# A change to a kernel

A Trainium2 kernel in Tile. Each change is traced through the code before it is run; then its result is given, and at the end why.

## The inputs

From the reference program:

~~~python
kernel_name = 'mk_macaron_d1_jaxref_r4_16e6c2'
_drawn_inputs = setup_inputs
def setup_inputs(seed: int=0):
    np.random.seed(seed)
    _w = jnp.asarray
    def _L0_attn_setup():
        import jax, jax.numpy as jnp
        import numpy as np
        B, T, C = (4, 1024, 256)
        H = 16
        LS = 64
        EPS = 1e-06
        def rmsnorm(x, w):
            xf = x.astype(jnp.float32)
            y = xf * jax.lax.rsqrt(jnp.mean(xf * xf, axis=-1, keepdims=True) + EPS)
            return y.astype(x.dtype) * w
        key = jax.random.key(seed)
        k1, k2, k3 = jax.random.split(key, 3)
        x = jax.random.normal(k1, (B, T, C), dtype=jnp.float32)
        w_qkv = jax.random.normal(k2, (C, 3 * C), dtype=jnp.float32) * (1.0 / np.sqrt(C))
        ln_w = jnp.ones((C,), dtype=jnp.float32)
        w_proj = jax.random.normal(k3, (C, C), dtype=jnp.float32) * (1.0 / np.sqrt(C))
        return {'x': x, 'w_qkv': w_qkv, 'ln_w': ln_w, 'w_proj': w_proj}
    _L0_attn_in = _L0_attn_setup()
    def _L0_ffn_setup():
        import jax, jax.numpy as jnp
        import numpy as np
        B, S, H = (4, 512, 256)
        E, K = (8, 2)
        I_R, I_S = (4 * H, 8 * H)
        CAP_FACTOR = 1.25
        SCALE = 1.0
        key = jax.random.key(seed)
        ks = jax.random.split(key, 9)
        std = 0.02
        return {'x': jax.random.normal(ks[0], (B, S, H), jnp.float32), 'router_w': std * jax.random.normal(ks[1], (E, H), jnp.float32), 'rg': std * jax.random.normal(ks[2], (E, H, I_R), jnp.float32), 'ru': std * jax.random.normal(ks[3], (E, H, I_R), jnp.float32), 'rd': std * jax.random.normal(ks[4], (E, I_R, H), jnp.float32), 'sg': std * jax.random.normal(ks[5], (H, I_S), jnp.float32), 'su': std * jax.random.normal(ks[6], (H, I_S), jnp.float32), 'sd': std * jax.random.normal(ks[7], (I_S, H), jnp.float32)}
    _L0_ffn_in = _L0_ffn_setup()
    _d = {'L0_attn_x': _L0_attn_in['x'], 'L0_attn_w_qkv': _L0_attn_in['w_qkv'], 'L0_attn_ln_w': _L0_attn_in['ln_w'], 'L0_attn_w_proj': _L0_attn_in['w_proj'], 'L0_ffn_router_w': _L0_ffn_in['router_w'], 'L0_ffn_rg': _L0_ffn_in['rg'], 'L0_ffn_ru': _L0_ffn_in['ru'], 'L0_ffn_rd': _L0_ffn_in['rd'], 'L0_ffn_sg': _L0_ffn_in['sg'], 'L0_ffn_su': _L0_ffn_in['su'], 'L0_ffn_sd': _L0_ffn_in['sd']}
    _x0 = _d['L0_attn_x']
    _d['L0_attn_x'] = jax.random.normal(jax.random.fold_in(jax.random.key(seed), 1), (2, 2048, 256), dtype=_x0.dtype)
    del _x0
    return _d
def setup_inputs(seed=0):
    import zlib
    import numpy as np
    out = dict(_drawn_inputs(seed))
    spreads = {'L0_attn_ln_w': (1.0, 0.2)}
    factors = {'L0_ffn_router_w': 3.758, 'L0_ffn_rg': 3.293, 'L0_ffn_ru': 3.254, 'L0_ffn_rd': 3.248}
    for name, (base, spread) in spreads.items():
        noise = np.random.default_rng([zlib.crc32(name.encode()), seed]).standard_normal(out[name].shape)
        drawn = base * np.exp(spread * noise) if base else spread * noise
        out[name] = jnp.asarray(drawn.astype(out[name].dtype))
    for name, factor in factors.items():
        out[name] = (out[name] * factor).astype(out[name].dtype)
    return out
~~~

## The kernel

This version passes the check below.

~~~python
from contextlib import ExitStack, nullcontext
import concourse.bass as bass
import concourse.tile as tile
from concourse import mybir
from concourse._compat import with_exitstack
from concourse.masks import make_identity
F32 = mybir.dt.float32
F32R = mybir.dt.float32r
F16 = mybir.dt.float16
BF16 = mybir.dt.bfloat16
I32 = mybir.dt.int32
U32 = mybir.dt.uint32
AF = mybir.ActivationFunctionType
ALU = mybir.AluOpType
AX = mybir.AxisListType
PSUM = bass.MemoryType.PSUM
DRAM = bass.MemoryType.DRAM
P = 128
H = 256
T = 4096
XW = 260
RT = 10
NB = 8
BT = 512
E = 8
CAP = 640
IR = 1024
IS = 2048
LN_EPS = 1e-5
RMS_EPS = 1.1920929e-07
SUBS = ((0, 384), (384, 256))
TERMS = ((0, 0), (0, 1), (1, 0))
class Ring:
    def __init__(self, pool):
        self.x = [pool.tile([P, 2, RT * P], F32R, name=f"ring{i}") for i in range(2)]
        self.pos = 4
        self.segs = []
    def take(self, n, align=1):
        p = -(-self.pos // align) * align
        self.pos = p + n
        seg = {"p": p, "n": n, "free": False}
        self.segs.append(seg)
        return seg
    def may(self, seg, t):
        q = seg["p"] + t % seg["n"] - RT
        return all(s["free"] for s in self.segs if s is not seg and s["p"] <= q < s["p"] + s["n"])
    def col(self, seg, t):
        return (seg["p"] + t % seg["n"]) % RT * P
    def runs(self, seg, t, nt):
        out = []
        while nt:
            c = self.col(seg, t)
            n = min(nt, RT - c // P)
            out.append((c, n))
            t, nt = t + n, nt - n
        return out
class Net:
    def __init__(self, ctx, tc):
        self.tc = tc
        self.nc = nc = tc.nc
        pool = lambda name, bufs, **k: ctx.enter_context(tc.tile_pool(name=name, bufs=bufs, **k))
        self.cst = pool("cst", 1)
        self.wsh = pool("wsh", 1)
        self.tok = pool("tok", 6)
        self.ring = Ring(pool("xt", 1))
        self.sm = pool("sm", 2)
        self.dr = pool("dr", 1, space=DRAM)
        self.ps_gu = pool("ps_gu", 3, space=PSUM)
        self.pend = None
        self.anchor = None
        c = self.cst
        self.ident = c.tile([P, P], F32, name="ident")
        make_identity(nc, self.ident)
        self.tri = c.tile([P, P], BF16, name="tri")
        nc.gpsimd.memset(self.tri, 1.0)
        nc.gpsimd.affine_select(
            out=self.tri, in_=self.tri, pattern=[[1, P]], compare_op=ALU.is_gt,
            fill=0.0, base=0, channel_multiplier=-1)
        self.ones = c.tile([P, P], BF16, name="ones")
        nc.gpsimd.memset(self.ones, 1.0)
        self.iota8 = c.tile([P, E], F32, name="iota8")
        for e in range(E):
            nc.gpsimd.memset(self.iota8[:, e:e + 1], float(e))
        self.mhalf = c.tile([P, 8], F32, name="mhalf")
        nc.gpsimd.memset(self.mhalf, -0.5)
        self.e1 = c.tile([P, 4], F32, name="e1")
        nc.gpsimd.memset(self.e1, 2.718281828459045)
        tk = c.tile([P, 32], I32, name="tk")
        nc.gpsimd.iota(tk, pattern=[[P, 32]], base=0, channel_multiplier=1)
        self.tokid = c.tile([P, 32], F32, name="tokid")
        nc.vector.tensor_copy(self.tokid, tk)
    def phase(self, name, ntok, nout, nx=1):
        ctx = ExitStack()
        tc = self.tc
        pool = lambda n, bufs, **k: ctx.enter_context(
            tc.tile_pool(name=f"{name}_{n}", bufs=bufs, reuse_waits="tile", **k))
        self.ntok = ntok
        self.hp = pool("hp", 2)
        self.xs = pool("xs", nx)
        self.raw = pool("raw", 2)
        self.at = pool("at", 1)
        self.ps_out = pool("po", nout, space=PSUM)
        self.ps_m = pool("pm", 5 - nout, space=PSUM)
        ctx.callback(lambda: self.defer(None))
        return ctx
    def m1(self, shape, dt, name):
        return self.ps_m.tile(shape, dt, name=name, tag="m")
    def defer(self, f):
        p, self.pend = self.pend, f
        if p is not None:
            p()
    def split(self, hi, lo, src, eng="act"):
        nc = self.nc
        if eng == "act":
            nc.scalar.copy(hi, src)
        else:
            nc.vector.tensor_copy(hi, src)
        nc.vector.tensor_tensor(out=lo, in0=src, in1=hi.bitcast(F32), op=ALU.subtract)
    def load_router(self, router_w):
        nc = self.nc
        r = self.raw.tile([E, H], F32, name="rtr", tag="raw2")
        nc.sync.dma_start(out=r, in_=router_w)
        self.rwt = self.cst.tile([P, 2, P], F32R, name="rwt")
        nc.vector.memset(self.rwt.bitcast(F32), 0.0)
        p = self.m1([P, 2, E], F32, "prt")
        for k in range(2):
            nc.tensor.transpose(p[:, k, :], r[:, k * P:(k + 1) * P], self.ident[:E, :E])
        self.split(self.rwt[:, :, 0:E], self.rwt[:, :, E:2 * E], p)
    def load_shared(self, sg, su, sd):
        nc = self.nc
        w = self.wsh
        self.sgu = w.tile([P, 16, 2, 2, 2, P], F32R, name="sgu")
        self.sdw = w.tile([P, 16, 2, H], F32R, name="sdw")
        for c in range(0, 16, 2):
            r = self.raw.tile([P, 2, 2, 2 * P], F32, name=f"rs{c}", tag="raw")
            for i, s in enumerate((sg, su)):
                nc.sync.dma_start(
                    out=r[:, i], in_=s[:, c * P:(c + 2) * P].rearrange("(k p) f -> p k f", p=P))
            for j in range(2):
                src = r[:, :, :, j * P:(j + 1) * P]
                self.split(self.sgu[:, c + j, 0], self.sgu[:, c + j, 1], src)
            r2 = self.raw.tile([P, 2, H], F32, name=f"rd{c}", tag="raw2")
            nc.sync.dma_start(out=r2, in_=sd[c * P:(c + 2) * P].rearrange("(k p) f -> p k f", p=P))
            self.split(self.sdw[:, c:c + 2, 0], self.sdw[:, c:c + 2, 1], r2)
    def stats(self, x, mv, rstd):
        nc = self.nc
        st = self.sm.tile([P, 6], F32, name="st")
        nc.vector.bn_stats(out=st, in_=x)
        nc.vector.bn_aggr(out=mv, in_=st)
        ve = self.sm.tile([P, 1], F32, name="ve")
        nc.vector.tensor_scalar_add(ve, mv[:, 1:2], LN_EPS)
        nc.gpsimd.tensor_tensor(out=rstd, in0=ve, in1=self.mhalf[:, :1], op=ALU.pow)
    def normalize(self, x, X, mv, rstd):
        self.nc.vector.tensor_scalar(
            out=X, in0=x, scalar1=mv[:, 0:1], scalar2=rstd, op0=ALU.subtract, op1=ALU.mult)
    def transpose_split(self, X, hi, lo):
        p = self.m1([P, 2, P], F32, "ptx")
        for k in range(2):
            self.nc.tensor.transpose(p[:, k, :], X[:, k * P:(k + 1) * P], self.ident)
        self.split(hi, lo, p)
    def to_ring(self, X, seg, t):
        c = self.ring.col(seg, t)
        self.transpose_split(X, *[x[:, :, c:c + P] for x in self.ring.x])
    def front_new(self):
        fb = {"X": [None] * 4, "n": 0}
        fb["mv"] = self.sm.tile([P, 4, 2], F32, name="mv")
        fb["rstd"] = self.sm.tile([P, 4], F32, name="rstd")
        return fb
    def route_init(self, n):
        nc = self.nc
        c = self.cst
        R = {"sc": False, "key": f"scatter{n}"}
        R["run"] = c.tile([P, E], BF16, name=f"run{n}")
        nc.gpsimd.memset(R["run"], 0.0)
        R["xg"] = self.dr.tile([E * CAP, XW], F32, name=f"xg{n}")
        R["acc"] = self.dr.tile([T, H], F32, name=f"acc{n}")
        return R
    def logits(self, fb, t0, nt):
        nc = self.nc
        p = self.m1([P, nt, 2 * E], F32, "pl")
        if nt == 1:
            (c, _), = self.ring.runs(fb["seg"], t0, 1)
            for k in range(2):
                for a in range(2):
                    nc.tensor.matmul(
                        p[:, 0, :], lhsT=self.ring.x[a][:, k, c:c + P], rhs=self.rwt[:, k, 0:2 * E],
                        start=(k == 0 and a == 0), stop=(k == 1 and a == 1))
        else:
            pl = self.m1([P, nt * P], F32, "plt")
            n = 0
            for c, m in self.ring.runs(fb["seg"], t0, nt):
                for k in range(2):
                    for a in range(2):
                        nc.tensor.matmul(
                            pl[:, n:n + m * P], lhsT=self.rwt[:, k, :], rhs=self.ring.x[a][:, k, c:c + m * P],
                            start=(k == 0 and a == 0), stop=(k == 1 and a == 1))
                n += m * P
            lt = self.xs.tile([2 * E, BT], F32, name="lt", bufs=1)[:, :n]
            nc.scalar.copy(lt, pl[:2 * E])
            for t in range(nt):
                nc.tensor.transpose(p[:, t, :], lt[:, t * P:(t + 1) * P], self.ident[:2 * E, :2 * E])
        if t0 == 0:
            fb["L"] = self.sm.tile([P, 4, E], F32, name="L")
        L = fb["L"][:, t0:t0 + nt, :]
        nc.vector.tensor_copy(L, p[:, :, 0:E])
        nc.vector.tensor_tensor(out=L, in0=L, in1=p[:, :, E:2 * E], op=ALU.add)
        yield
    def route(self, R, b, fb):
        nc = self.nc
        sm = self.sm
        mv, rstd = fb["mv"], fb["rstd"]
        js = slice(b * 4, b * 4 + 4)
        rs = sm.tile([P, 4], F32, name="rs")
        nc.vector.tensor_tensor(out=rs, in0=rstd, in1=rstd, op=ALU.mult)
        nc.vector.tensor_tensor(out=rs, in0=rs, in1=mv[:, :, 1], op=ALU.mult)
        nc.vector.tensor_scalar_add(rs, rs, RMS_EPS)
        nc.gpsimd.tensor_tensor(out=rs, in0=rs, in1=self.mhalf[:, :4], op=ALU.pow)
        yield
        L = fb["L"]
        nc.vector.tensor_tensor(out=L, in0=L, in1=rs.unsqueeze(2).to_broadcast([P, 4, E]), op=ALU.mult)
        mx = sm.tile([P, 4, E], F32, name="mx")
        ix = sm.tile([P, 4, E], U32, name="ix")
        for t in range(4):
            nc.vector.max(out=mx[:, t, :], in_=L[:, t, :])
            nc.vector.max_index(out=ix[:, t, :], in_max=mx[:, t, :], in_values=L[:, t, :])
        dl = sm.tile([P, 4], F32, name="dl")
        nc.vector.tensor_tensor(out=dl, in0=mx[:, :, 1], in1=mx[:, :, 0], op=ALU.subtract)
        nc.gpsimd.tensor_tensor(out=dl, in0=self.e1, in1=dl, op=ALU.pow)
        ef = sm.tile([P, 4, 2], F32, name="ef")
        nc.vector.tensor_copy(ef, ix[:, :, 0:2])
        yield
        oh = sm.tile([P, 4, 2, E], F32, name="oh")
        nc.vector.tensor_tensor(
            out=oh, in0=ef.unsqueeze(3).to_broadcast([P, 4, 2, E]),
            in1=self.iota8.unsqueeze(1).unsqueeze(1).to_broadcast([P, 4, 2, E]), op=ALU.is_equal)
        M = sm.tile([P, 4, E], BF16, name="M")
        nc.vector.tensor_tensor(out=M, in0=oh[:, :, 0, :], in1=oh[:, :, 1, :], op=ALU.add)
        C = sm.tile([P, 4, E], BF16, name="C")
        nc.vector.tensor_copy(C[:, 0, :], R["run"])
        for t in range(3):
            nc.vector.tensor_tensor(out=C[:, t + 1, :], in0=C[:, t, :], in1=M[:, t, :], op=ALU.add)
        nc.vector.tensor_tensor(out=R["run"], in0=C[:, 3, :], in1=M[:, 3, :], op=ALU.add)
        yield
        pp = self.m1([P, 4, E], F32, "pp")
        nc.tensor.matmul(pp, lhsT=self.tri, rhs=M, start=True, stop=False)
        nc.tensor.matmul(pp, lhsT=self.ones, rhs=C, start=False, stop=True)
        pk = sm.tile([P, 4, 2, E], F32, name="pk")
        nc.vector.tensor_tensor(
            out=pk, in0=oh, in1=pp.unsqueeze(2).to_broadcast([P, 4, 2, E]), op=ALU.mult)
        pos = sm.tile([P, 4, 2], F32, name="pos")
        nc.vector.tensor_reduce(out=pos, in_=pk, axis=AX.X, op=ALU.add)
        yield
        df = sm.tile([P, 4, 2], F32, name="df")
        nc.vector.scalar_tensor_tensor(
            out=df, in0=ef, scalar=float(CAP), in1=pos, op0=ALU.mult, op1=ALU.add)
        nc.vector.tensor_scalar(
            out=pos, in0=pos, scalar1=float(CAP), scalar2=8192.0, op0=ALU.is_ge, op1=ALU.mult)
        nc.vector.tensor_tensor(out=df, in0=df, in1=pos, op=ALU.add)
        di = sm.tile([P, 4, 2], I32, name="di")
        nc.vector.tensor_copy(di, df)
        w1 = sm.tile([P, 4], F32, name="w1")
        nc.vector.tensor_scalar_add(w1, dl, 1.0)
        nc.vector.reciprocal(w1, w1)
        nc.vector.tensor_scalar_mul(w1, w1, 0.5)
        nc.vector.tensor_tensor(out=dl, in0=dl, in1=w1, op=ALU.mult)
        nc.vector.tensor_tensor(out=w1, in0=w1, in1=dl, op=ALU.subtract)
        yield
        for t in range(4):
            with self.tc.issue_after(self.anchor.ins) if self.anchor else nullcontext():
                self.scatter(R, b, fb, t, di, w1, dl, ef)
            yield
    def scatter(self, R, b, fb, t, di, w1, dl, ef):
        nc = self.nc
        if True:
            X = fb["X"][t]
            for c, v in ((0, self.tokid[:, b * 4 + t:b * 4 + t + 1]), (1, w1[:, t:t + 1]), (2, dl[:, t:t + 1]),
                         (3, ef[:, t, 0:1])):
                nc.gpsimd.tensor_copy(X[:, H + c:H + c + 1], v)
            for k in range(2):
                i = nc.gpsimd.indirect_dma_start(
                    out=R["xg"][:, :],
                    out_offset=bass.IndirectOffsetOnAxis(ap=di[:, t, k:k + 1], axis=0),
                    in_=X, in_offset=None, bounds_check=E * CAP - 1, oob_is_err=False).ins
                if R["sc"]:
                    self.tc.declare_no_dep(i, group=R["key"], reason="each scatter writes rows of its own")
                R["sc"] = True
                self.tc.add_to_no_dep_group(R["key"], i)
    def gate_up(self, wc, runs, h, tanh=False):
        nc = self.nc
        n = sum(m for _, m in runs) * P
        ps = []
        for i in range(2):
            p = self.ps_gu.tile([P, n], F32, name="pgu", tag="gu")
            o = 0
            for c, m in runs:
                j = 0
                for k in range(2):
                    for (w, a) in TERMS:
                        nc.tensor.matmul(
                            p[:, o:o + m * P], lhsT=wc[:, w, i, k, :], rhs=self.ring.x[a][:, k, c:c + m * P],
                            start=(j == 0), stop=(j == 5))
                        j += 1
                o += m * P
            ps.append(p)
            if i == 0:
                s = self.hp.tile([P, BT], F32, name="sl", tag="sl")[:, :n]
                if tanh:
                    nc.scalar.activation(s, p, AF.Tanh, scale=0.5)
                    nc.vector.scalar_tensor_tensor(
                        out=s, in0=s, scalar=1.0, in1=p, op0=ALU.add, op1=ALU.mult)
                else:
                    nc.scalar.activation(s, p, AF.Silu)
                yield
        nc.vector.tensor_tensor(out=s, in0=s, in1=ps[1], op=ALU.mult)
        self.split(h[0], h[1], s)
        yield
    def down(self, outs, nt, h, wd, c, nch):
        nc = self.nc
        for t in range(nt):
            o = outs[t // 2][:, (t % 2) * H:(t % 2 + 1) * H]
            for j, (a, w) in enumerate(TERMS):
                nc.tensor.matmul(
                    o, lhsT=h[a][:, t * P:(t + 1) * P], rhs=wd[:, w, :],
                    start=(c == 0 and j == 0 and t % 2 == 0), stop=(c == nch - 1 and j == 2),
                    skip_group_check=True)
    def hbuf(self):
        hh = self.hp.tile([P, self.ntok], F32R, name="hh")
        hl = self.hp.tile([P, self.ntok], F32R, name="hl")
        return hh, hl
    def res_load(self, src, b):
        res = []
        for i in range(2):
            r = self.tok.tile([P, 2, H], F32, name="xr", bufs=2)
            self.nc.sync.dma_start(
                out=r, in_=src[b * BT + i * 2 * P:b * BT + (i + 1) * 2 * P].rearrange("(t p) f -> p t f", p=P))
            res.append(r)
        return res
    def shared(self, b, seg, src, dst, tanh=False, res=None):
        nc = self.nc
        outs = [self.ps_out.tile([P, BT], F32, name="po", tag="po") for _ in range(2)]
        for c in range(16):
            if c == 2 and res is None:
                res = self.res_load(src, b)
            h = self.hbuf()
            yield from self.gate_up(self.sgu[:, c], self.ring.runs(seg, 0, 4), h, tanh)
            def fin(c=c, h=h):
                self.down(outs, 4, h, self.sdw[:, c], c, 16)
                if c < 15:
                    return
                for i in range(2):
                    nc.vector.scalar_tensor_tensor(
                        out=res[i], in0=outs[i].rearrange("p (t f) -> p t f", f=H), scalar=0.25 if tanh else 0.5,
                        in1=res[i], op0=ALU.mult, op1=ALU.add)
                    nc.sync.dma_start(
                        out=dst[b * BT + i * 2 * P:b * BT + (i + 1) * 2 * P].rearrange("(t p) f -> p t f", p=P),
                        in_=res[i])
            self.defer(fin)
            yield
    def expert_load(self, R, e, hold):
        nc = self.nc
        xe = [None] * 5
        hold["id"] = self.sm.tile([P, 5], I32, name="eid")
        hold["w"] = self.sm.tile([P, 5], F32, name="ew")
        for t in range(7):
            if t < 5:
                xe[t] = self.tok.tile([P, XW], F32, name="y")
                nc.sync.dma_start(out=xe[t], in_=R["xg"][e * CAP + t * P:e * CAP + (t + 1) * P])
            if t == 1:
                hold["seg"] = self.ring.take(5, 5)
            if t >= 2:
                x = xe[t - 2]
                self.to_ring(x, hold["seg"], t - 2)
                w = hold["w"][:, t - 2:t - 1]
                nc.gpsimd.tensor_copy(hold["id"][:, t - 2:t - 1], x[:, H:H + 1])
                nc.vector.tensor_scalar(
                    out=w, in0=x[:, H + 3:H + 4], scalar1=float(e), scalar2=x[:, H + 1:H + 2],
                    op0=ALU.is_equal, op1=ALU.mult)
                nc.vector.tensor_tensor(out=w, in0=w, in1=x[:, H + 2:H + 3], op=ALU.add)
            yield
    def experts(self, R, rg, ru, rd, cur, after):
        nc = self.nc
        for e in range(E):
            seg, ids, wts = cur["seg"], cur["id"], cur["w"]
            outs = [self.ps_out.tile([P, BT], F32, name="po", tag="po") for _ in range(3)]
            cur = {}
            nxt = self.expert_load(R, e + 1, cur) if e < E - 1 else after()
            for c in range(8):
                r = self.raw.tile([P, 2, 2, P], F32, name="re", tag="raw")
                for i, s in enumerate((rg, ru)):
                    nc.sync.dma_start(
                        out=r[:, i], in_=s[e, :, c * P:(c + 1) * P].rearrange("(k p) f -> p k f", p=P))
                r2 = self.raw.tile([P, H], F32, name="re2", tag="raw2")
                nc.sync.dma_start(out=r2, in_=rd[e, c * P:(c + 1) * P])
                wc = self.raw.tile([P, 2, 2, 2, P], F32R, name="wc")
                self.split(wc[:, 0], wc[:, 1], r)
                wd = self.raw.tile([P, 2, H], F32R, name="wd")
                self.split(wd[:, 0], wd[:, 1], r2)
                h = self.hbuf()
                for t0, n in SUBS:
                    hs = [a[:, t0:t0 + n] for a in h]
                    for _ in self.gate_up(wc, self.ring.runs(seg, t0 // P, n // P), hs):
                        pass
                def fin(e=e, c=c, h=h, wd=wd, outs=outs, ids=ids, wts=wts):
                    self.down(outs, 5, h, wd, c, 8)
                    if c < 7:
                        return
                    key = R["key"], e
                    for t in range(5):
                        eo = self.raw.tile([P, H], F32, name="eo", bufs=4)
                        o = outs[t // 2][:, (t % 2) * H:(t % 2 + 1) * H]
                        if t % 2:
                            nc.scalar.activation(eo, o, AF.Copy, scale=wts[:, t:t + 1])
                        else:
                            nc.vector.tensor_scalar_mul(eo, o, wts[:, t:t + 1])
                        i = nc.gpsimd.indirect_dma_start(
                            out=R["acc"][:, :], out_offset=bass.IndirectOffsetOnAxis(ap=ids[:, t:t + 1], axis=0),
                            in_=eo, in_offset=None, bounds_check=T - 1, oob_is_err=False, compute_op=ALU.add).ins
                        if t:
                            self.tc.declare_no_dep(i, group=str(key), reason="an expert's tokens are distinct")
                        self.tc.add_to_no_dep_group(str(key), i)
                self.defer(fin)
                next(nxt, None)
            seg["free"] = True
            for _ in nxt:
                pass
    def attn_init(self, w_qkv, ln_w, w_proj):
        nc = self.nc
        a = self.at
        self.wqkv = a.tile([P, 2, 2, 3 * H], F32R, name="wqkv")
        self.wpr = a.tile([P, 2, 2, H], F32R, name="wpr")
        for k in range(2):
            for c0, n in ((0, 2 * H), (2 * H, H)):
                r = a.tile([P, 2 * H], F32, name="rq", tag="q32")[:, :n]
                nc.sync.dma_start(out=r, in_=w_qkv[k * P:(k + 1) * P, c0:c0 + n])
                self.split(self.wqkv[:, 0, k, c0:c0 + n], self.wqkv[:, 1, k, c0:c0 + n], r)
        wp = w_proj.rearrange("(j r c) f -> r j c f", r=2, c=16)
        for k in range(2):
            r = a.tile([P, H], F32, name="rp", tag="yy")
            for j in range(8):
                nc.sync.dma_start(out=r[j * 16:(j + 1) * 16], in_=wp[k, j])
            self.split(self.wpr[:, 0, k], self.wpr[:, 1, k], r)
        self.lnw = a.tile([P, H], F32, name="lnw")
        nc.sync.dma_start(out=self.lnw, in_=ln_w.unsqueeze(0).to_broadcast([P, H]))
        self.id16 = a.tile([P, P], F16, name="id16")
        nc.vector.tensor_copy(self.id16, self.ident)
        self.mask = a.tile([P, 64], F32, name="mask")
        m2 = a.tile([P, 64], F32, name="m2")
        for m, base in ((self.mask, 0), (m2, -64)):
            nc.gpsimd.memset(m, 0.0)
            nc.gpsimd.affine_select(
                out=m, in_=m, pattern=[[-1, 64]], compare_op=ALU.is_ge, fill=-3.0e38,
                base=base, channel_multiplier=1)
        nc.vector.tensor_copy(self.mask[64:P], m2[64:P])
        self.QS = a.tile([P, 8, 2, 2, 4, 16], F16, name="QS")
        nc.gpsimd.memset(self.QS, 0.0)
        self.V2 = []
        for i in range(2):
            v = a.tile([P, 2, 2, 8, 34], F16, name=f"V2{i}")
            nc.gpsimd.memset(v[:, :, 0, :, 32:33], 1.0)
            nc.gpsimd.memset(v[:, :, 1, :, 32:33], 0.0)
            self.V2.append(v)
    def attn_tile(self, R, j, x2, new_fb):
        nc = self.nc
        a = self.at
        y = self.tok.tile([P, H], F32, name="y")
        nc.sync.dma_start(out=y, in_=R["acc"][j * P:(j + 1) * P])
        yield
        yield
        mv = self.sm.tile([P, 2], F32, name="amv")
        rstd = self.sm.tile([P, 1], F32, name="arstd")
        self.stats(y, mv, rstd)
        yield
        X = a.tile([P, H], F32, name="Xa")
        self.normalize(y, X, mv, rstd)
        yield
        V2 = self.V2[j % 2]
        hi = a.tile([P, 2, P], F32R, name="axh")
        lo = a.tile([P, 2, P], F32R, name="axl")
        self.transpose_split(X, hi, lo)
        yield
        yield
        pqk = self.m1([P, 2, H], F32, "pqk")
        self.project(pqk.rearrange("p a b -> p (a b)"), hi, lo, self.wqkv[:, :, :, 0:2 * H])
        ss = self.sm.tile([P, 2], F32, name="ss")
        qk = a.tile([P, 2, H], F32, name="qk", tag="q32")
        for i in range(2):
            nc.scalar.activation(qk[:, i, :], pqk[:, i, :], AF.Square, accum_out=ss[:, i:i + 1])
        nc.vector.tensor_scalar(
            out=ss, in0=ss, scalar1=1.0 / H, scalar2=1e-6, op0=ALU.mult, op1=ALU.add)
        nc.gpsimd.tensor_tensor(out=ss, in0=ss, in1=self.mhalf[:, :2], op=ALU.pow)
        yield
        yield
        for i in range(2):
            nc.vector.scalar_tensor_tensor(
                out=qk[:, i, :], in0=pqk[:, i, :], scalar=ss[:, i:i + 1], in1=self.lnw,
                op0=ALU.mult, op1=ALU.mult)
        for i in range(2):
            if i == 0:
                for r in range(2):
                    src = qk[:, 0, :].rearrange("p (j r c) -> p j r c", r=2, c=16)[:, :, r, :]
                    src = src.unsqueeze(2).to_broadcast([P, 8, 2, 16])
                    s = self.QS[:, :, r, r]
                    nc.scalar.copy(s[:, :, 0:2, :], src)
                    self.anchor = nc.gpsimd.tensor_tensor(
                        out=s[:, :, 2:4, :], in0=src, in1=s[:, :, 0:2, :], op=ALU.subtract)
            else:
                s = a.tile([P, 16, 4, 16], F16, name="ks")
                src = qk[:, 1, :].rearrange("p (h c) -> p h c", c=16).unsqueeze(2).to_broadcast([P, 16, 2, 16])
                nc.scalar.copy(s[:, :, 0::2, :], src)
                self.anchor = nc.gpsimd.tensor_tensor(
                    out=s[:, :, 1::2, :], in0=src, in1=s[:, :, 0::2, :], op=ALU.subtract)
        QT = a.tile([P, 2, 16, 64], F16, name="QT")
        KT = a.tile([P, 8, P], F16, name="KT")
        for g in range(2):
            nc.sync.dma_start_transpose(
                out=QT[:, g], in_=self.QS[g * 64:(g + 1) * 64].rearrange("p j r s a c -> p (j r s a c)"))
        nc.sync.dma_start_transpose(out=KT, in_=s.rearrange("p h a c -> p (h a c)"))
        yield
        pv = self.m1([P, H], F32, "pv")
        self.project(pv, hi, lo, self.wqkv[:, :, :, 2 * H:])
        vs = a.tile([P, 2, H], F16, name="vs")
        nc.scalar.copy(vs[:, 0, :], pv)
        nc.vector.tensor_tensor(out=vs[:, 1, :], in0=pv, in1=vs[:, 0, :], op=ALU.subtract)
        yield
        S = a.tile([P, 16, 64], F32, name="S")
        for g in range(2):
            p = self.m1([P, 8, 64], F32, "psc")
            for jj in range(8):
                nc.tensor.matmul(
                    p[:, jj, :], lhsT=QT[:, g, 2 * jj:2 * jj + 2, :].rearrange("p r q -> p (r q)"),
                    rhs=KT[:, jj, g * 64:(g + 1) * 64], start=True, stop=True)
            nc.vector.tensor_tensor(
                out=S[:, g * 8:(g + 1) * 8, :], in0=p,
                in1=self.mask.unsqueeze(1).to_broadcast([P, 8, 64]), op=ALU.add)
            yield
        mx = self.sm.tile([P, 16], F32, name="amx")
        nc.vector.tensor_reduce(out=mx, in_=S, axis=AX.X, op=ALU.max)
        self.anchor = nc.gpsimd.tensor_tensor(
            out=S, in0=S, in1=mx.unsqueeze(2).to_broadcast([P, 16, 64]), op=ALU.subtract)
        for g in range(2):
            for d in range(2):
                nc.scalar.copy(
                    V2[d * 64:(d + 1) * 64, g, :, :, 0:32],
                    vs[g * 64:(g + 1) * 64].rearrange("p l (j c) -> p l j c", c=32))
        yield
        nc.scalar.activation(S, S, AF.Exp, scale=0.25)
        yield
        e16 = a.tile([P, 16, 2, 64], F16, name="e16")
        nc.scalar.copy(e16[:, :, 0, :], S)
        self.anchor = nc.gpsimd.tensor_tensor(out=e16[:, :, 1, :], in0=S, in1=e16[:, :, 0, :], op=ALU.subtract)
        ET = a.tile([P, 16, P], F16, name="ET")
        nc.sync.dma_start_transpose(out=ET, in_=e16.rearrange("p h l k -> p (h l k)"))
        yield
        yield
        Y = a.tile([P, 2, 8, 16], F32, name="Y", tag="yy")
        for g in range(2):
            py = self.m1([P, 8, 33], F32, "py")
            for jj in range(8):
                for l in range(2):
                    nc.tensor.matmul(
                        py[:, jj, :], lhsT=ET[:, g * 8 + jj, :], rhs=V2[:, g, l, jj, 0:33], start=(l == 0), stop=(l == 1))
            rc = self.sm.tile([P, 8], F32, name="rc")
            nc.vector.reciprocal(rc, py[:, :, 32])
            for r in range(2):
                sl = slice(r * 64, (r + 1) * 64)
                nc.vector.tensor_tensor(
                    out=Y[sl, g], in0=py[sl, :, r * 16:(r + 1) * 16],
                    in1=rc[sl].unsqueeze(2).to_broadcast([64, 8, 16]), op=ALU.mult)
            yield
        p = self.m1([P, 2, 2, 64], F32, "pyt")
        for g in range(2):
            nc.tensor.transpose(
                p[:, g].rearrange("p r q -> p (r q)"), Y[:, g].rearrange("p j c -> p (j c)"), self.ident)
        yt = [a.tile([P, 2, P], F32R, name=f"yt{i}") for i in range(2)]
        self.split(*[t.rearrange("p r (g q) -> p r g q", q=64) for t in yt], p.rearrange("p g r q -> p r g q"))
        yield
        po = self.m1([P, H], F32, "pao")
        self.project(po, yt[0], yt[1], self.wpr)
        nc.vector.tensor_tensor(out=y, in0=po, in1=y, op=ALU.add)
        nc.sync.dma_start(out=x2[j * P:(j + 1) * P], in_=y)
        yield
        yield from self.front_steps(y, j % 4, new_fb)
    def project(self, ps, hi, lo, w):
        i = 0
        for k in range(2):
            for (x, v) in TERMS:
                self.nc.tensor.matmul(
                    ps, lhsT=(hi, lo)[x][:, k, :], rhs=w[:, v, k, :], start=(i == 0), stop=(i == 5))
                i += 1
    def front_steps(self, y, t, new_fb):
        fb = new_fb(t)
        self.stats(y, fb["mv"][:, t, :], fb["rstd"][:, t:t + 1])
        yield
        X = self.xs.tile([P, XW], F32, name="X")
        fb["X"][t] = X
        self.normalize(y, X[:, :H], fb["mv"][:, t, :], fb["rstd"][:, t:t + 1])
        yield
        while not self.ring.may(fb["seg"], t):
            yield "stall"
        self.to_ring(X, fb["seg"], t)
        fb["n"] += 1
        yield
    def load_tile(self, src, b, t):
        y = self.tok.tile([P, H], F32, name="y")
        self.nc.sync.dma_start(out=y, in_=src[b * BT + t * P:b * BT + (t + 1) * P])
        return y
    def block_front(self, src, b, fb):
        for t in range(4):
            y = self.load_tile(src, b, t)
            yield
            yield from self.front_steps(y, t, lambda t: fb)
class Tiles:
    def __init__(self, make, count, gap):
        self.make, self.count, self.gap = make, count, gap
        self.slot = 0
        self.live = []
        self.extra = []
        self.nxt = 0
    def done(self):
        return self.nxt == self.count and not self.live
    def steps(self):
        if self.slot == self.nxt * self.gap and self.nxt < self.count:
            self.live.append(self.make(self.nxt))
            self.nxt += 1
        for g in list(self.extra):
            r = next(g, "end")
            if r == "end":
                self.extra.remove(g)
            elif r != "stall":
                yield
        for g in list(self.live):
            r = next(g, "end")
            if r == "end":
                self.live.remove(g)
            elif r == "stall":
                return
            yield
        self.slot += 1
def run_slots(tiles, until):
    while not until():
        for _ in tiles.steps():
            pass
def drive(main, tiles, rate):
    credit = 0.0
    side = iter(())
    per = 1.0
    left = 0
    steps = []
    for _ in main:
        credit += 1.0
        for _ in range(2):
            if next(side, "end") == "end":
                break
        if credit >= rate:
            for _ in side:
                pass
            credit -= rate
            if not tiles.done():
                side = tiles.steps()
    for _ in side:
        pass
@with_exitstack
def macaron(ctx, tc, x, w_qkv, ln_w, w_proj, router_w, rg, ru, rd, sg, su, sd, out):
    nc = tc.nc
    x = x.rearrange("b s h -> (b s) h")
    out = out.rearrange("b s h -> (b s) h")
    n = Net(ctx, tc)
    R1 = n.route_init(0)
    R2 = n.route_init(1)
    R2["acc"] = out
    x2 = n.dr.tile([T, H], F32, name="x2")
    fbs = {}
    def new_fb(h, b):
        def get(t):
            if t == 0:
                fb = fbs[(h, b)] = n.front_new()
                if h == 1 and b > NA:
                    fb["seg"] = fbs[(1, NA)]["seg"]
                else:
                    fb["seg"] = n.ring.take(1 if h == 1 and b == NA else 4)
            return fbs[(h, b)]
        return get
    def tail(R, h, b, t):
        fb = fbs[(h, b)]
        if h == 1 and b >= NA:
            yield from n.logits(fb, t, 1)
        elif t == 3:
            yield from n.logits(fb, 0, 4)
        if t == 3:
            yield from n.route(R, b, fbs[(h, b)])
    def tile1(j):
        b, t = divmod(j, 4)
        y = n.load_tile(x, b, t)
        yield
        yield
        yield from n.front_steps(y, t, new_fb(1, b))
        yield from tail(R1, 1, b, t)
    def tile2(j):
        b, t = divmod(j, 4)
        yield from n.attn_tile(R1, j, x2, new_fb(2, b))
        yield from tail(R2, 2, b, t)
    def ready(h, b):
        return lambda: (h, b) in fbs and fbs[(h, b)]["n"] == 4
    def plain_front(src, b, key, align=1, seg=None):
        fb = fbs[key] = n.front_new()
        fb["seg"] = seg or n.ring.take(4, align)
        return n.block_front(src, b, fb)
    def all_shared(key, b, src, dst, **k):
        seg = fbs[key]["seg"]
        yield from n.shared(b, seg, src, dst, **k)
        seg["free"] = True
    def fill(R):
        for e in range(E):
            z = n.raw.tile([P, 5, XW], F32, name="zero")
            nc.gpsimd.memset(z, 0.0)
            nc.vector.tensor_scalar_add(z[:, :, H], n.tokid[:, 0:5], float(T + e * CAP))
            nc.sync.dma_start(out=R["xg"][e * CAP:(e + 1) * CAP].rearrange("(t p) f -> p t f", p=P), in_=z)
            yield
    with n.phase("a", BT, 2, 10):
        n.load_router(router_w)
        tiles = Tiles(tile1, 32, GAP_A)
        run_slots(tiles, ready(1, 0))
        n.load_shared(sg, su, sd)
        for _ in fill(R1):
            pass
        for b in range(NA):
            run_slots(tiles, ready(1, b))
            if b == 2:
                tiles.extra.append(fill(R2))
                for i in range(NA, NB):
                    nc.sync.dma_start(out=R1["acc"][i * BT:(i + 1) * BT], in_=x[i * BT:(i + 1) * BT])
            drive(all_shared((1, b), b, x, R1["acc"]), tiles, RATE_A)
        fbs[(1, NA)]["seg"]["free"] = True
        run_slots(tiles, tiles.done)
        cur = {}
        for _ in n.expert_load(R1, 0, cur):
            pass
    with n.phase("b", CAP, 3):
        n.experts(R1, rg, ru, rd, cur, lambda: plain_front(x, NA, (3, NA), 2))
    with n.phase("c", BT, 2, 6):
        n.attn_init(w_qkv, ln_w, w_proj)
        tiles = Tiles(tile2, 32, GAP_C)
        segs = [n.ring.take(4) for _ in range(NA + 1, NB)]
        for b in range(NA, NB):
            if b < NB - 1:
                nxt = plain_front(x, b + 1, (3, b + 1), seg=segs[b - NA])
            run_slots(tiles, ready(3, b))
            if b < NB - 1:
                tiles.extra.append(nxt)
            drive(all_shared((3, b), b, R1["acc"], R1["acc"], tanh=True), tiles, RATE_C)
        for b in range(8):
            run_slots(tiles, ready(2, b))
            drive(all_shared((2, b), b, x2, R2["acc"], tanh=True), tiles, RATE_C)
        run_slots(tiles, tiles.done)
        cur = {}
        for _ in n.expert_load(R2, 0, cur):
            pass
    with n.phase("d", CAP, 3):
        n.experts(R2, rg, ru, rd, cur, lambda: iter(()))
NA = 5
RATE_A = 1.3
GAP_A = 3
RATE_C = 2.2
GAP_C = 5
_INS = ['L0_attn_x', 'L0_attn_w_qkv', 'L0_attn_ln_w', 'L0_attn_w_proj', 'L0_ffn_router_w', 'L0_ffn_rg',
        'L0_ffn_ru', 'L0_ffn_rd', 'L0_ffn_sg', 'L0_ffn_su', 'L0_ffn_sd']
_OUTS = [((2, 2048, 256), 'float32')]
def kernel(**inputs):
    import numpy as _np
    import concourse.bacc as _bacc
    import concourse.tile as _tile
    from concourse import mybir as _mybir
    from concourse.bass_utils import run_bass_kernel_spmd as _run
    nc = _bacc.Bacc("TRN2", target_bir_lowering=False, num_devices=1)
    arrays, args = {}, []
    for name in _INS:
        a = _np.ascontiguousarray(inputs[name])
        arrays[f"in_{name}_dram"] = a
        args.append(nc.dram_tensor(f"in_{name}_dram", a.shape, _mybir.dt.from_np(a.dtype), kind="ExternalInput").ap())
    for i, (shape, dtype) in enumerate(_OUTS):
        dt = _mybir.dt.from_np(_np.dtype(dtype))
        args.append(nc.dram_tensor(f"out_{i}_dram", shape, dt, kind="ExternalOutput").ap())
    with _tile.TileContext(nc, schedule_with_timeline_sim=True) as tc:
        macaron(tc, *args)
    r = _run(nc, [arrays], core_ids=[0])
    got = tuple(r.results[0][f"out_{i}_dram"] for i in range(len(_OUTS)))
    return got[0]
~~~

## The check

Each version is built for the chip and then run in the instruction-level simulator with its race detector on. The run must end, and the outputs must be finite and agree with the reference within bounds. A version can fail by a data race, a semaphore race, a deadlock, NaN or inf, wrong values, a read of memory that it has not written, or a refusal by the build. The simulator fills memory that was never written with NaN and refuses most reads of bytes that still belong to an earlier tile. Tile gives a tile its slot at its first write; tiles of one tag take their slots in the order in which the code first writes them, while other ready work may be reordered; a deadlock over slots is found when the kernel is built.

## Change 1, to the kernel above

~~~diff
--- before.py
+++ after.py
@@ -18,7 +18,8 @@
 P = 128
 H = 256
 T = 4096
-XW = 260
+XW = H + 4
+UP = 2048.0
 RT = 10
 NB = 8
 BT = 512
@@ -61,7 +62,7 @@
         pool = lambda name, bufs, **k: ctx.enter_context(tc.tile_pool(name=name, bufs=bufs, **k))
         self.cst = pool("cst", 1)
         self.wsh = pool("wsh", 1)
-        self.tok = pool("tok", 6)
+        self.tok = pool("tok", YB)
         self.ring = Ring(pool("xt", 1))
         self.sm = pool("sm", 2)
         self.dr = pool("dr", 1, space=DRAM)
@@ -148,19 +149,24 @@
         nc.vector.bn_stats(out=st, in_=x)
         nc.vector.bn_aggr(out=mv, in_=st)
         ve = self.sm.tile([P, 1], F32, name="ve")
-        nc.vector.tensor_scalar_add(ve, mv[:, 1:2], LN_EPS)
+        nc.vector.tensor_scalar(
+            out=ve, in0=mv[:, 1:2], scalar1=LN_EPS, scalar2=1.0 / UP ** 2, op0=ALU.add, op1=ALU.mult)
         nc.gpsimd.tensor_tensor(out=rstd, in0=ve, in1=self.mhalf[:, :1], op=ALU.pow)
-    def normalize(self, x, X, mv, rstd):
-        self.nc.vector.tensor_scalar(
-            out=X, in0=x, scalar1=mv[:, 0:1], scalar2=rstd, op0=ALU.subtract, op1=ALU.mult)
-    def transpose_split(self, X, hi, lo):
-        p = self.m1([P, 2, P], F32, "ptx")
-        for k in range(2):
-            self.nc.tensor.transpose(p[:, k, :], X[:, k * P:(k + 1) * P], self.ident)
-        self.split(hi, lo, p)
-    def to_ring(self, X, seg, t):
-        c = self.ring.col(seg, t)
-        self.transpose_split(X, *[x[:, :, c:c + P] for x in self.ring.x])
+    def planes(self, x, xp, mv, rstd):
+        nc = self.nc
+        z = self.tok.tile([P, H], F32, name="z", bufs=2)
+        nc.vector.tensor_scalar(
+            out=z, in0=x, scalar1=mv[:, 0:1], scalar2=rstd, op0=ALU.subtract, op1=ALU.mult)
+        nc.scalar.mul(xp[:, 0:H], z, 1.0 / UP)
+        nc.vector.scalar_tensor_tensor(
+            out=xp[:, H:2 * H], in0=xp[:, 0:H], scalar=-UP, in1=z, op0=ALU.mult, op1=ALU.add)
+    def turn(self, xp, hi, lo):
+        xt = self.tok.tile([P, 4, P], F16, name="xt", bufs=XTB)
+        self.nc.sync.dma_start_transpose(out=xt, in_=xp[:, 0:2 * H])
+        self.spread(xt, hi, lo)
+    def spread(self, xt, hi, lo):
+        self.nc.gpsimd.tensor_copy(hi, xt[:, 0:2])
+        self.nc.scalar.mul(lo, xt[:, 2:4], 1.0 / UP)
     def front_new(self):
         fb = {"X": [None] * 4, "n": 0}
         fb["mv"] = self.sm.tile([P, 4, 2], F32, name="mv")
@@ -195,10 +201,11 @@
                             pl[:, n:n + m * P], lhsT=self.rwt[:, k, :], rhs=self.ring.x[a][:, k, c:c + m * P],
                             start=(k == 0 and a == 0), stop=(k == 1 and a == 1))
                 n += m * P
-            lt = self.xs.tile([2 * E, BT], F32, name="lt", bufs=1)[:, :n]
-            nc.scalar.copy(lt, pl[:2 * E])
-            for t in range(nt):
-                nc.tensor.transpose(p[:, t, :], lt[:, t * P:(t + 1) * P], self.ident[:2 * E, :2 * E])
+            for h in range(0, nt, 2):
+                lt = self.xs.tile([2 * E, 2 * P], F32, name="lt", bufs=1)
+                nc.scalar.copy(lt, pl[:2 * E, h * P:(h + 2) * P])
+                for t in range(2):
+                    nc.tensor.transpose(p[:, h + t, :], lt[:, t * P:(t + 1) * P], self.ident[:2 * E, :2 * E])
         if t0 == 0:
             fb["L"] = self.sm.tile([P, 4, E], F32, name="L")
         L = fb["L"][:, t0:t0 + nt, :]
@@ -213,7 +220,8 @@
         rs = sm.tile([P, 4], F32, name="rs")
         nc.vector.tensor_tensor(out=rs, in0=rstd, in1=rstd, op=ALU.mult)
         nc.vector.tensor_tensor(out=rs, in0=rs, in1=mv[:, :, 1], op=ALU.mult)
-        nc.vector.tensor_scalar_add(rs, rs, RMS_EPS)
+        nc.vector.tensor_scalar(
+            out=rs, in0=rs, scalar1=1.0 / UP ** 2, scalar2=RMS_EPS, op0=ALU.mult, op1=ALU.add)
         nc.gpsimd.tensor_tensor(out=rs, in0=rs, in1=self.mhalf[:, :4], op=ALU.pow)
         yield
         L = fb["L"]
@@ -273,9 +281,10 @@
         nc = self.nc
         if True:
             X = fb["X"][t]
+            tag = X[:, H:XW]
             for c, v in ((0, self.tokid[:, b * 4 + t:b * 4 + t + 1]), (1, w1[:, t:t + 1]), (2, dl[:, t:t + 1]),
                          (3, ef[:, t, 0:1])):
-                nc.gpsimd.tensor_copy(X[:, H + c:H + c + 1], v)
+                nc.gpsimd.tensor_copy(tag[:, c:c + 1], v)
             for k in range(2):
                 i = nc.gpsimd.indirect_dma_start(
                     out=R["xg"][:, :],
@@ -358,24 +367,24 @@
             yield
     def expert_load(self, R, e, hold):
         nc = self.nc
-        xe = [None] * 5
-        hold["id"] = self.sm.tile([P, 5], I32, name="eid")
-        hold["w"] = self.sm.tile([P, 5], F32, name="ew")
-        for t in range(7):
-            if t < 5:
-                xe[t] = self.tok.tile([P, XW], F32, name="y")
-                nc.sync.dma_start(out=xe[t], in_=R["xg"][e * CAP + t * P:e * CAP + (t + 1) * P])
-            if t == 1:
-                hold["seg"] = self.ring.take(5, 5)
-            if t >= 2:
-                x = xe[t - 2]
-                self.to_ring(x, hold["seg"], t - 2)
-                w = hold["w"][:, t - 2:t - 1]
-                nc.gpsimd.tensor_copy(hold["id"][:, t - 2:t - 1], x[:, H:H + 1])
-                nc.vector.tensor_scalar(
-                    out=w, in0=x[:, H + 3:H + 4], scalar1=float(e), scalar2=x[:, H + 1:H + 2],
-                    op0=ALU.is_equal, op1=ALU.mult)
-                nc.vector.tensor_tensor(out=w, in0=w, in1=x[:, H + 2:H + 3], op=ALU.add)
+        rows = R["xg"][e * CAP:(e + 1) * CAP]
+        xt = self.at.tile([P, 4, CAP], F16, name="xe", tag="S")
+        nc.sync.dma_start_transpose(out=xt, in_=rows[:, 0:H].bitcast(F16))
+        tag = self.sm.tile([P, 5, 4], F32, name="tag")
+        nc.sync.dma_start(out=tag, in_=rows[:, H:XW].rearrange("(t p) f -> p t f", p=P))
+        yield
+        yield
+        ids = hold["id"] = self.sm.tile([P, 5], I32, name="eid")
+        w = hold["w"] = self.sm.tile([P, 5], F32, name="ew")
+        seg = hold["seg"] = self.ring.take(5, 5)
+        nc.gpsimd.tensor_copy(ids, tag[:, :, 0])
+        nc.vector.scalar_tensor_tensor(
+            out=w, in0=tag[:, :, 3], scalar=float(e), in1=tag[:, :, 1], op0=ALU.is_equal, op1=ALU.mult)
+        nc.vector.tensor_tensor(out=w, in0=w, in1=tag[:, :, 2], op=ALU.add)
+        yield
+        for t0, n in SUBS:
+            c = self.ring.col(seg, t0 // P)
+            self.spread(xt[:, :, t0:t0 + n], *[x[:, :, c:c + n] for x in self.ring.x])
             yield
     def experts(self, R, rg, ru, rd, cur, after):
         nc = self.nc
@@ -441,10 +450,8 @@
             self.split(self.wpr[:, 0, k], self.wpr[:, 1, k], r)
         self.lnw = a.tile([P, H], F32, name="lnw")
         nc.sync.dma_start(out=self.lnw, in_=ln_w.unsqueeze(0).to_broadcast([P, H]))
-        self.id16 = a.tile([P, P], F16, name="id16")
-        nc.vector.tensor_copy(self.id16, self.ident)
         self.mask = a.tile([P, 64], F32, name="mask")
-        m2 = a.tile([P, 64], F32, name="m2")
+        m2 = self.sm.tile([P, 64], F32, name="m2", bufs=1)
         for m, base in ((self.mask, 0), (m2, -64)):
             nc.gpsimd.memset(m, 0.0)
             nc.gpsimd.affine_select(
@@ -470,15 +477,14 @@
         rstd = self.sm.tile([P, 1], F32, name="arstd")
         self.stats(y, mv, rstd)
         yield
-        X = a.tile([P, H], F32, name="Xa")
-        self.normalize(y, X, mv, rstd)
+        xa = a.tile([P, 2 * H], F16, name="xa")
+        self.planes(y, xa, mv, rstd)
+        yield
         yield
         V2 = self.V2[j % 2]
-        hi = a.tile([P, 2, P], F32R, name="axh")
-        lo = a.tile([P, 2, P], F32R, name="axl")
-        self.transpose_split(X, hi, lo)
-        yield
-        yield
+        hi = a.tile([P, 2, P], F32R, name="axh", tag="th")
+        lo = a.tile([P, 2, P], F32R, name="axl", tag="tl")
+        self.turn(xa, hi, lo)
         pqk = self.m1([P, 2, H], F32, "pqk")
         self.project(pqk.rearrange("p a b -> p (a b)"), hi, lo, self.wqkv[:, :, :, 0:2 * H])
         ss = self.sm.tile([P, 2], F32, name="ss")
@@ -488,6 +494,11 @@
         nc.vector.tensor_scalar(
             out=ss, in0=ss, scalar1=1.0 / H, scalar2=1e-6, op0=ALU.mult, op1=ALU.add)
         nc.gpsimd.tensor_tensor(out=ss, in0=ss, in1=self.mhalf[:, :2], op=ALU.pow)
+        pv = self.m1([P, H], F32, "pv")
+        self.project(pv, hi, lo, self.wqkv[:, :, :, 2 * H:])
+        vs = a.tile([P, 2, H], F16, name="vs")
+        nc.scalar.copy(vs[:, 0, :], pv)
+        nc.vector.tensor_tensor(out=vs[:, 1, :], in0=pv, in1=vs[:, 0, :], op=ALU.subtract)
         yield
         yield
         for i in range(2):
@@ -516,13 +527,7 @@
                 out=QT[:, g], in_=self.QS[g * 64:(g + 1) * 64].rearrange("p j r s a c -> p (j r s a c)"))
         nc.sync.dma_start_transpose(out=KT, in_=s.rearrange("p h a c -> p (h a c)"))
         yield
-        pv = self.m1([P, H], F32, "pv")
-        self.project(pv, hi, lo, self.wqkv[:, :, :, 2 * H:])
-        vs = a.tile([P, 2, H], F16, name="vs")
-        nc.scalar.copy(vs[:, 0, :], pv)
-        nc.vector.tensor_tensor(out=vs[:, 1, :], in0=pv, in1=vs[:, 0, :], op=ALU.subtract)
-        yield
-        S = a.tile([P, 16, 64], F32, name="S")
+        S = a.tile([P, 16, 64], F32, name="S", tag="S")
         for g in range(2):
             p = self.m1([P, 8, 64], F32, "psc")
             for jj in range(8):
@@ -567,13 +572,14 @@
                     out=Y[sl, g], in0=py[sl, :, r * 16:(r + 1) * 16],
                     in1=rc[sl].unsqueeze(2).to_broadcast([64, 8, 16]), op=ALU.mult)
             yield
+        y = self.tok.tile([P, H], F32, name="y")
+        nc.sync.dma_start(out=y, in_=R["acc"][j * P:(j + 1) * P])
         p = self.m1([P, 2, 2, 64], F32, "pyt")
         for g in range(2):
             nc.tensor.transpose(
                 p[:, g].rearrange("p r q -> p (r q)"), Y[:, g].rearrange("p j c -> p (j c)"), self.ident)
-        yt = [a.tile([P, 2, P], F32R, name=f"yt{i}") for i in range(2)]
+        yt = [a.tile([P, 2, P], F32R, name=f"y{i}", tag=i) for i in ("th", "tl")]
         self.split(*[t.rearrange("p r (g q) -> p r g q", q=64) for t in yt], p.rearrange("p g r q -> p r g q"))
-        yield
         po = self.m1([P, H], F32, "pao")
         self.project(po, yt[0], yt[1], self.wpr)
         nc.vector.tensor_tensor(out=y, in0=po, in1=y, op=ALU.add)
@@ -592,12 +598,15 @@
         self.stats(y, fb["mv"][:, t, :], fb["rstd"][:, t:t + 1])
         yield
         X = self.xs.tile([P, XW], F32, name="X")
+        xp = X[:, 0:H].bitcast(F16)
         fb["X"][t] = X
-        self.normalize(y, X[:, :H], fb["mv"][:, t, :], fb["rstd"][:, t:t + 1])
+        self.planes(y, xp, fb["mv"][:, t, :], fb["rstd"][:, t:t + 1])
+        yield
         yield
         while not self.ring.may(fb["seg"], t):
             yield "stall"
-        self.to_ring(X, fb["seg"], t)
+        c = self.ring.col(fb["seg"], t)
+        self.turn(xp, *[x[:, :, c:c + P] for x in self.ring.x])
         fb["n"] += 1
         yield
     def load_tile(self, src, b, t):
@@ -762,6 +771,8 @@
 GAP_A = 3
 RATE_C = 2.2
 GAP_C = 5
+XTB = 2
+YB = 5
 _INS = ['L0_attn_x', 'L0_attn_w_qkv', 'L0_attn_ln_w', 'L0_attn_w_proj', 'L0_ffn_router_w', 'L0_ffn_rg',
         'L0_ffn_ru', 'L0_ffn_rd', 'L0_ffn_sg', 'L0_ffn_su', 'L0_ffn_sd']
 _OUTS = [((2, 2048, 256), 'float32')]
@@ -780,7 +791,7 @@
     for i, (shape, dtype) in enumerate(_OUTS):
         dt = _mybir.dt.from_np(_np.dtype(dtype))
         args.append(nc.dram_tensor(f"out_{i}_dram", shape, dt, kind="ExternalOutput").ap())
-    with _tile.TileContext(nc, schedule_with_timeline_sim=True) as tc:
+    with _tile.TileContext(nc) as tc:
         macaron(tc, *args)
     r = _run(nc, [arrays], core_ids=[0])
     got = tuple(r.results[0][f"out_{i}_dram"] for i in range(len(_OUTS)))
~~~

### Trace

1. Diff in order.
 - `XW = H + 4` is still 260. `UP = 2048.0`. `tok` goes from 6 bufs to `YB` = 5.
 - `stats`: `rstd` is scaled by UP. `planes`/`turn`/`spread` replace the PE transpose with F16 planes, a DMA transpose, and GpSimd and ScalarE copies. New tags: `z` (2), `xt` (2).
 - `logits`: `lt` is halved, in two trips. `route`: `rs` is rescaled. `scatter`: `tag` view.
 - `expert_load`: one DRAM transpose into `xe` (tag `S`, pool `at`) plus a `tag` load.
 - `attn_init`: `id16` goes, `m2` moves to `sm`.
 - `attn_tile`: `xa`, shared tags `th`/`tl`, `pv`/`vs` earlier, `S` tagged, `y` loaded again, some yields removed.
 - `front_steps`: `xp` view, one more yield. `schedule_with_timeline_sim` removed.

2. Scaling. Does `rstd` stay consistent? ve = (var+eps)/2^22, so pow -0.5 gives 2048 times the old value. z = 2048·xn; hi = f16(z/2048); lo = f16(z − 2048·hi), of magnitude at most about |xn|, so no overflow. `spread` multiplies lo by 1/2048: about 22 bits are kept. `route` forms rstd²·var, which carries 2^22, and `scalar1=1.0 / UP ** 2` removes it before RMS_EPS. No other reader of `rstd` remains. Consistent.

3. Layout. `xp` is [P,512] F16: hi in columns 0-255, lo in 256-511. The transpose output [P,4,P] has block m = columns 128m..128m+127, the form `KT` and `ET` use. `xt[:, 0:2]` is hi for k=0,1 and `xt[:, 2:4]` is lo. For experts, rows [640,512] F16 become [128,4,640]; 640 is a multiple of 16. SUBS slices are 0:384 and 384:640. The segment is aligned to 5 in a ring of 10, so `col` gives contiguous columns without wrap. The dtype is 2 bytes and the destination SBUF; slots are padded to 32 B. All transposes are issued from `nc.sync`, a single stream, so the Trainium skill's corruption of two streams does not apply.

4. Who writes the bytes that are read? `planes` writes all 512 halves; `scatter` writes columns 256-259. `fill` writes every row of `xg`: zeros, with T+... in column H. A padding row therefore has zero planes, zero weights and an id above T-1, which is skipped. Can an F16 pair viewed as F32 be NaN during the scatter? An all-ones F32 exponent needs the upper half to have F16 exponent 31, which finite values lack. It closes.

5. Engine legality. The GpSimd copy in `spread` reads SBUF `xt` and writes ring or `th`, no PSUM. The other GpSimd copies read `tag` and SBUF. `scalar_tensor_tensor` on strided `tag` columns has [P,5] everywhere: (t3==e)·t1, then +t2, as before.

6. Ring order. `expert_load` has no `may` test. Experts take 25-29, 30-34, ..., 60-64, so neighbours use opposite halves. Expert e+1 writes the half of e-1, whose gate reads are earlier in code. Segment (3,5) is 66-69; less 10 is 56-59, expert 6, freed. (3,6) at 70-73 needs expert 7, marked free before the drain of `nxt`. (3,7) needs (3,5). (2,b) needs only segments two or three back. No endless stall. In phase a, (1,5) is the single slot 24, whose 14 belongs to (1,2). Its turn is at slot s, logits at s+1, the next turn at s+3; closed.

7. X slots. Phase a, gap 3: X of t=0 at 0, t=3 at 9, turn at 11, logits 12, route 13-17, scatter 18. Allocations up to 18 number 7 of 10. Phase c, gap 5: t=3 at 15, turn 17, scatter 24; allocations 0,5,10,15,20 make 5, plus one for an extra front, 6 of 6. The last case t=3 scatters at 27, with 15,20,25 live. Phase b has one X, but key 3 never scatters and its fronts are sequential. Closed.

8. Single-buffer `at` tiles at gap 5. Tile start 0, stats 2, planes 3, turn and `vs` at 5, QT/KT 7, S 8-9, `vs` last read at 10. The next tile writes `vs` at 10. `live` runs the older tile first, so the read is earlier in code. `th`/`tl`: hi/lo are used entirely in step 5, since `pv` moved there, and yt entirely in step 16; no cross hold. S at 8 is last read at 12, next written at 13. `xa` is written at 3 and read at 5. Y is written at 14-15, read at 16, next written at 19. All fit.

9. PSUM `m`, 3 bufs in phase c. `pqk` stays live from 5 to 7; `pv` closes inside its step. `plt` and `pl` add two: 3 together, and those release inside their step. `lt` with one buffer: the second half waits for two transposes that precede it. Closed.

10. `y`: the first copy lives 0-3, the second 16-18, so with 5 buffers there is ample room even with an extra front. Can the second load of `R["acc"]` see other bytes than the first? Phase c rewrites only blocks 5-7, in three drives of 48 yields / 2.2, about 22 slots each, 65 in all. Extra fronts take 5 yields × 4 = 20 slots. Tile j=20 begins at slot 100. Tiles below 20 read unwritten-over rows. Values agree.

11. DRAM order: the bitcast read of `rows` touches the same `xg` rows as the grouped scatters, and Tile tracks the access; the no-dep declaration covers scatters only. Removing the timeline option leaves dependencies alone.

12. Space in phase c, bytes per partition.
 - cst 2464, wsh 98304, ring 20480.
 - tok: 5120+2048+2048+4096 = 13312.
 - sm: 2×1728+256 = 3712. Persistent: 138272.
 - hp 4096+8192 = 12288. xs 6×1056+1024 = 7360.
 - at: wqkv 12288, wpr 4096, q32 2048, yy 1024, lnw 1024, mask 256, QS 4096, V2 4352, xa 1024, th/tl 2048, ks 2048, QT 4096, KT 2048, vs 1024, S slot 5120 (the `xe` size), e16 4096, ET 4096 = 54784.
 - Total 212704 against 208 KiB = 212992, the usable size the Trainium skill's SBUF page gives approximately. It fits, by less than 288 B.
 - Phase a: 138272+12288+11584+22720+5120 = 189984. Phase b is smaller.

13. Weighing: no certain fault was found. The riskiest new access is the strided DRAM transpose of `rows[:, 0:H].bitcast(F16)`; every byte comes from `fill` or `scatter`, and the [128,4,640] layout closes its values. The remaining risks are the small space margin and builder limits on that transpose, which the printed lines do not show. The forecast is that the version passes.

Verdict before the run: it passes the check (chance of passing: 77 in 100).

### Result

The version passed the check.

## Why change 1 passed

A near version deadlocked:

~~~text
DeadlockException: Deadlock detected!
Tile y_10803 (needed by I-10804, InstDMACopy from kernel.py::618) is waiting for a slot of tag 'y' (without tag= or offset=, a tile's tag is its name) of pool 'tok' (bufs=5); all of that tag's slots are held by y_10244, y_10268, y_10440, y_10514, y_10538.
Tile yth_10249 (needed by I-10251, InstTensorCopy from kernel.py::116) is waiting for a slot of tag 'th' of pool 'c_at' (bufs=1); all of that tag's slots are held by axh_10034.
If the tiles on a line above must be live at the same time, raise bufs= for their tag or give some of them another tag.
  line 799, in kernel: with _tile.TileContext(nc) as tc:
~~~

From that version to this one (the hunks that bear on the fault; 9 others are left out):

~~~diff
--- before.py
+++ after.py
@@ -485,7 +485,5 @@
         hi = a.tile([P, 2, P], F32R, name="axh", tag="th")
         lo = a.tile([P, 2, P], F32R, name="axl", tag="tl")
-        self.spread(xt, hi, lo)
-        yield
-        yield
+        self.turn(xa, hi, lo)
         pqk = self.m1([P, 2, H], F32, "pqk")
         self.project(pqk.rearrange("p a b -> p (a b)"), hi, lo, self.wqkv[:, :, :, 0:2 * H])
@@ -497,4 +495,9 @@
             out=ss, in0=ss, scalar1=1.0 / H, scalar2=1e-6, op0=ALU.mult, op1=ALU.add)
         nc.gpsimd.tensor_tensor(out=ss, in0=ss, in1=self.mhalf[:, :2], op=ALU.pow)
+        pv = self.m1([P, H], F32, "pv")
+        self.project(pv, hi, lo, self.wqkv[:, :, :, 2 * H:])
+        vs = a.tile([P, 2, H], F16, name="vs")
+        nc.scalar.copy(vs[:, 0, :], pv)
+        nc.vector.tensor_tensor(out=vs[:, 1, :], in0=pv, in1=vs[:, 0, :], op=ALU.subtract)
         yield
         yield
@@ -525,10 +528,4 @@
         nc.sync.dma_start_transpose(out=KT, in_=s.rearrange("p h a c -> p (h a c)"))
         yield
-        pv = self.m1([P, H], F32, "pv")
-        self.project(pv, hi, lo, self.wqkv[:, :, :, 2 * H:])
-        vs = a.tile([P, 2, H], F16, name="vs")
-        nc.scalar.copy(vs[:, 0, :], pv)
-        nc.vector.tensor_tensor(out=vs[:, 1, :], in0=pv, in1=vs[:, 0, :], op=ALU.subtract)
-        yield
         S = a.tile([P, 16, 64], F32, name="S", tag="S")
         for g in range(2):
@@ -584,5 +581,4 @@
         yt = [a.tile([P, 2, P], F32R, name=f"y{i}", tag=i) for i in ("th", "tl")]
         self.split(*[t.rearrange("p r (g q) -> p r g q", q=64) for t in yt], p.rearrange("p g r q -> p r g q"))
-        yield
         po = self.m1([P, H], F32, "pao")
         self.project(po, yt[0], yt[1], self.wpr)
~~~

The place most exposed is the one-buffer tags `th`/`tl` (pool `at`), shared by `axh`/`axl` and `yt` of different attention tiles, started five slots apart.

In the near version, call s the step at which `spread` fills `axh`; the printed hunks do not fix its number. Counting yields from there, `pv` reads `axh` last at step s+5. `yt` comes at step s+14 and is projected at s+15. When tile j is at step s+14, tile j+2, begun ten slots later, is at step s+4 and still holds `axh`; its `pv` projection is written one slot later. The message shows this: `yth_10249` waits for tag `th`, "held by axh_10034". Likely the cycle closes because the later `pv` needs a slot of tag `m` behind `pao`, whose projection needs `yt`. `y_10803` waiting behind five held `y` tiles is likely downstream.

In this version `self.turn(xa, hi, lo)`, both projections and the `vs` writes stand at step 5 without a yield between. The split into `yt` and `self.project(po, yt[0], yt[1], self.wpr)` stand together at step 16. Each use of `th`/`tl` has its last reader in code before another tile's first write. The deciding rule comes from the setup and the message: one tag's tiles are first written in code order, and a slot must be released first. The original kernel gave `axh`, `axl` and `yt` separate tags.

The trace in hindsight. The step that decided it is 8: "hi/lo are used entirely in step 5, since `pv` moved there, and yt entirely in step 16; no cross hold". Recounting the yields gives the same steps. The byte total in step 12 recounts to 212704 against about 208 KiB, with less than 288 B spare. Step 11, that removing the timeline option leaves dependencies alone, rested on the builder's unprinted behaviour. The pass settles the doubts in step 13: the space margin and the builder's acceptance of the strided DRAM transpose. What the transpose does on a chip is not run.

To carry over. When staggered tiles share a one-buffer tag between two uses, count the yields from each use's first write to its last read, and check that no other tile's first write of that tag falls between them in code order.
